# A change to a kernel

A Trainium2 kernel in raw Bass. Each change is traced through the code before it is run; then its result is given, and at the end why.

## The inputs

From the reference program:

~~~python
kernel_name = 'mk_gnn_resnorm_d1_gnn_r32_ce6c53'
~~~

The reference program's inputs, by name, type and shape:

~~~text
x: float32 [3125, 128]
src: int32 [53125]
dst: int32 [53125]
edge_attr_64: float32 [53125, 64]
L0_gnn_u: float32 [1, 4]
L0_gnn_W1: float32 [192, 128]
L0_gnn_b1: float32 [128]
L0_gnn_g1: float32 [128]
L0_gnn_be1: float32 [128]
L0_gnn_W2: float32 [256, 256]
L0_gnn_b2: float32 [256]
L0_gnn_g2: float32 [256]
L0_gnn_be2: float32 [256]
L0_gnn_Wl: float32 [256, 128]
L0_gnn_bl: float32 [128]
~~~

## The kernel

This version passes the check below. Parts that the changes do not touch are left out, as marked.

~~~python
from contextlib import ExitStack
import concourse.bass as bass
from concourse import mybir
F32 = mybir.dt.float32
BF16 = mybir.dt.bfloat16
I32 = mybir.dt.int32
ALU = mybir.AluOpType
ACT = mybir.ActivationFunctionType
AX_X = mybir.AxisListType.X
P = 128
EPS = 1e-5
TINY = 1e-20
TILES = 4
GROUP = TILES * P
U = 4
KEEP = 3
WIN = 64
BEYOND = 64
WIDE = 256
EARLY = 3
QUAD = 32
def gnn_kernel(nc, E, x, xt, src, dst, dst_rows, ea, W1, b1, g1, be1, W2, b2, g2, be2, Wl, bl, out):
    N, F = x.shape
    NI, FE = ea.shape[0], ea.shape[1] // 2
    H2 = W2.shape[1] // P
    NT = 25
    PN = N // NT
    NG = NI * U
    assert F == P and FE * 2 == P and NT * PN == N and H2 == 2
    assert (NG - 1) * GROUP < E <= NG * GROUP
    YROWS = 25 * P
    NB = (N + WIDE) // WIDE
    NAGG = NB * WIDE
    assert NAGG >= N + WIN and NI % 2 == 0
    CH = 4 * PN
    CHUNKS = [(c, min(CH, N - c)) for c in range(0, N, CH)]
    NC = len(CHUNKS)
    DVE_MEAN = 2
    DVE_RELU = 4
    DVE_NORM = [0, 0, 0, 0, 2, 2, 1]
    BATCH = [(t, min(4, NT - t)) for t in range(0, NT, 4)]
    XLOADS = [BATCH[0:1], BATCH[1:2], BATCH[2:4], BATCH[4:]]
    YSAVES = [BATCH[0:2], BATCH[2:4], BATCH[4:6], BATCH[6:]]
    ytab = nc.dram_tensor("ytab", (YROWS, F), F32, kind="Internal").ap()
    h2x_dram = nc.dram_tensor("h2x_dram", (P, H2, N), F32, kind="Internal").ap()
    spill = nc.dram_tensor("spill", (NI, P, TILES * F), F32, kind="Internal").ap()
    rc_dram = nc.dram_tensor("rc_dram", (N,), F32, kind="Internal").ap()
    hot_dram = nc.dram_tensor("hot_dram", (NI, P, U * TILES * WIN), BF16, kind="Internal").ap()
    ctx = ExitStack()
    with ctx:
        def sb(name, shape, dt=F32):
            return ctx.enter_context(nc.sbuf_tensor(name, shape, dt))
        def pb(name, shape):
            return ctx.enter_context(nc.psum_tensor(name, shape, F32))
        def sem(name):
            return ctx.enter_context(nc.semaphore(name))
        GF = TILES * F
# ... lines 58 to 71 left out
        agg = sb("agg", [P, NAGG])
# ... lines 73 to 78 left out
        w1e = sb("w1e", [P, 2, F])
        iota = sb("iota", [P, WIN])
# ... lines 81 to 87 left out
        RCN = NI // 2 - 5
        XTP = NT // RCN
        RCP = 5
        RCW = N // RCP
        CUTS = [(0, PN // 16 * 16), (PN // 16 * 16, PN)]
        NODEIN = 16 * ((H2 + len(CUTS)) * (RCN + 1) + 3 + 3 * H2)
        TAB = 16 * (len(CUTS) * len(YSAVES) + 1)
# ... lines 95 to 97 left out
        giota = hotb[:, :, :].rearrange("p q w -> p (q w)").bitcast(F32)
        at = NI * KEEP * GF
        def tail(n):
            nonlocal at
            at -= n
            return res[:, at:at + n]
        xt0 = tail(N)
        ysb = tail(NT * F)
        dsti = tail(TILES * NG)
        drow = tail(GROUP)
        drowb = tail(P)
        drowf = tail(GROUP)
        rowst = tail(4)
        lows = tail(NG)[0:1, :]
# ... lines 112 to 116 left out
        def head(n):
            nonlocal near
            near += n
            return res[:, near - n:near]
# ... lines 121 to 138 left out
        XP = 10
        XW = XP * NT
        XN = PN // XP
        XLAST = (PN - XN * XP) * NT
        w2x = agg[:, 0:H2 * P]
        h2x = agg[:, 3 * GF:3 * GF + H2 * XW]
        xgt = [agg[:, (1 + k) * GF:(2 + k) * GF] for k in range(2)]
        assert H2 * XW <= 512 and XLAST and XN % 2 == 0 and XN + 1 <= (NI * KEEP * GF - N) // (KEEP * GF) - 1
        psT = [pb(f"psT{i}", [P, 512]) for i in range(2)]
        psH = [pb(f"psH{i}", [P, GF]) for i in range(2)]
        psC = [pb(f"psC{i}", [P, GF]) for i in range(2)]
        psS = pb("psS", [P, 512])
        psX = pb("psX", [P, 512])
        psA = [psH[0], psH[1], psC[0], psC[1]]
        psP = [psH[0], psH[1], psT[0], psC[1]]
        gram = psT[0][:, F:2 * F]
        negu = psX[:, 0:F].unsqueeze(1).broadcast_to([P, TILES, F])
        COLS = [(k, min(512, NAGG - k)) for k in range(0, NAGG, 512)]
        psK = [psT[1], psC[0], psH[0]]
        assert NG <= P and WIN * U <= 512
        BANK = [psT[0], psT[1], psS] + psA
        s_x = [sem(f"x_loaded{k}") for k in range(len(XLOADS))]
        s_w1x = sem("w1x_loaded")
        s_w = sem("w_loaded")
        s_rows = sem("dst_loaded")
        s_src = sem("src_loaded")
        s_cols = sem("cols_loaded")
        s_ident = sem("ident_ready")
        s_pool = sem("pool_chain")
        s_wsgn = sem("w1_signed")
        s_dv = sem("dve_chain")
        s_rowf = sem("rows_as_float")
        s_rowt = sem("rows_turned")
# ... lines 172 to 182 left out
        gathered = [[sem(f"gathered{p}_{i}") for i in range(U)] for p in range(2)]
# ... lines 184 to 186 left out
        h_ready = sem("h_ready")
# ... lines 188 to 253 left out
        def c(i, n=1):
            return col[:, i:i + n]
        def resg(i, q):
            return res[:, bass.ds((i * KEEP + q) * GF, GF)]
        def slot(i, par, q):
            return resg(i, q) if q < KEEP else away[par]
        def tiles(g):
            return g.rearrange("p (j f) -> p j f", j=TILES)
        def first(i, q, back_by):
            return isinstance(i, int) and U * i + q < back_by
        def normalise(act, b, zv, zov):
            t0, n = BATCH[b]
            act.wait_ge(s_ln, b + 1)
            for t in range(t0, t0 + n - DVE_NORM[b]):
                act.activation(zov[:, t, :], zv[:, t, :], ACT.Identity, bias=nm3[0:PN, t:t + 1],
                               scale=rs3[0:PN, t:t + 1]).then_inc(s_zo, 1)
        def counts_out(q):
            q.dma_start(cntc[0:PN, :], cnt[0:1, 0:N]).then_inc(s_cc, 16)
        def counts_to_dram(q):
            q.wait_ge(s_rc, 2)
            q.dma_start(rc_dram.rearrange("(p t) -> p t", t=NT), cntc[0:PN, :]).then_inc(s_rcd, 16)
        def counts_back(q, k):
            if k == 0:
                q.wait_ge(s_rcd, 16)
                q.wait_ge(agg_set, 2)
            cut = slice(k * RCW, (k + 1) * RCW)
            q.dma_start(cnt[:, cut], rc_dram[cut].partition_broadcast(P)).then_inc(s_rcb, 16)
        def invert_counts(dve):
            dve.wait_ge(s_cc, 16)
            dve.tensor_scalar(cntc[0:PN, :], cntc[0:PN, :], 1.0, None, ALU.max).then_inc(s_rc, 1)
            dve.wait_ge(s_rc, 1)
            dve.reciprocal(cntc[0:PN, :], cntc[0:PN, :]).then_inc(s_rc, 1)
        def general(dve, resg):
# ... lines 287 to 295 left out
            dve.tensor_tensor(loc[:, :, :], loc[:, :, :],
                              psT[0][:, 0:NG].unsqueeze(1).broadcast_to([P, TILES, NG]), ALU.add).then_inc(g_iota, 1)
            with dve.Fori(0, NI) as i:
                for q in range(U):
# ... lines 300 to 306 left out
                    with dve.Fori(0, NB) as b:
# ... lines 308 to 312 left out
                        dve.wait_ge(g_hot, NB * g + b + 1)
                        dve.tensor_scalar(now, now, float(WIDE), None, ALU.add).then_inc(g_iota, 1)
                        dve.wait_ge(g_summed, NB * g + b + 1)
                        a = agg[:, bass.ds(b * WIDE, WIDE)]
                        n = cnt[:, bass.ds(b * WIDE, WIDE)]
                        dve.tensor_tensor(a, a, psH[0][:, 0:WIDE], ALU.add)
                        dve.tensor_tensor(n, n, psH[1][:, 0:WIDE], ALU.add).then_inc(g_added, 1)
                        dve.wait_ge(g_added, NB * g + b + 1)
            none = res[:, NI * KEEP * GF - NAGG:NI * KEEP * GF]
            dve.tensor_scalar(none, cnt[:, :], 0.0, None, ALU.is_equal).then_inc(g_added, 1)
            dve.wait_ge(g_added, NB * NG + 1)
            dve.sem_inc(s_masked, 1)
# ... lines 325 to 331 left out
        def _(sp):
# ... lines 333 to 338 left out
            sp.wait_ge(s_w, 1)
            sp.dma_start(w1e[0:FE, 0, :], W1[F:F + FE, :]).then_inc(s_cols, 16)
            sp.dma_start(w1e[FE:P, 1, :], W1[F:F + FE, :]).then_inc(s_cols, 16)
            sp.dma_start(w2x, W2[0:F, :]).then_inc(s_cols, 16)
            for k, v in ((C_G, g1), (C_BE, be1), (C_B1, b1)):
                sp.dma_start(c(k), v.rearrange("(p a) -> p a", a=1)).then_inc(s_cols, 16)
            sp.wait_ge(s_zr, 1)
            sp.dma_start(ytab[N:YROWS, :], zeros[0:YROWS - N, :]).then_inc(s_tab, 16)
            def load_ea(i, half):
                if not first(i, 0, U):
                    sp.wait_ge(prod_ready, U * (i - 1) + 2 * half + 2)
                at = slice(half * 4 * P, (half + 1) * 4 * P)
                sp.dma_start(eat[:, at], ea[bass.ds(i, 1), :, at].rearrange("i p e -> (i p) e")
                             ).then_inc(ea_loaded[half], 16)
            def spill_out(i, par):
                sp.wait_ge(h_ready, U * i + U)
                sp.dma_start(spill[bass.ds(i, 1), :, :].rearrange("a p f -> (a p) f"), away[par]).then_inc(spilled[par], 16)
            for half in range(2):
                load_ea(0, half)
# ... lines 358 to 366 left out
            for k, v in enumerate((g2, be2, b2)):
                for h in range(H2):
                    sp.dma_start(k2[:, 2 * k + h:2 * k + h + 1],
                                 v[h * P:(h + 1) * P].rearrange("(p a) -> p a", a=1)).then_inc(s_nodein, 16)
            for half in range(2):
                load_ea(1, half)
            with sp.Fori(0, NI // 2 - 1) as k:
                for par in range(2):
                    i = 2 * k + par
                    load_ea(i + 2, 0)
                    spill_out(i, par)
                    load_ea(i + 2, 1)
            spill_out(NI - 2, 0)
            sp.wait_ge(s_wide, 1)
            wide = sp.value_load(rowi[0:1, 0:1], min_val=0, max_val=N)
            def load_hot(i, par):
                sp.dma_start((hotb, hotb2)[par][:, :, :].rearrange("p q w -> p (q w)"),
                             hot_dram[bass.ds(i, 1), :, :].rearrange("a p w -> (a p) w")
                             ).then_inc(hot_back[par], 16)
            def load_back(i):
                sp.wait_ge(m_ready, U * i + 1)
                sp.sem_inc(slot_passed, 1)
                sp.wait_ge(reload, 16 * (i + 1))
                sp.sem_inc(slot_passed, 1)
                sp.dma_start(resg(i, 0), spill[bass.ds(i + 1, 1), :, :].rearrange("a p f -> (a p) f")
                             ).then_inc(reload, 16)
            h2v = h2.rearrange("p (h t c) -> p h t c", h=H2, t=NT)
            xnv2 = xn[0:PN, :].rearrange("p (t f) -> p t f", t=NT)
            def load_nodes(k, half):
                for h in range(H2 if half == 0 else 0):
                    sp.dma_start(h2v[:, h, bass.ds(k * XTP, XTP), :],
                                 h2x_dram[:, h, bass.ds(k * XTP * PN, XTP * PN)].rearrange("p (t c) -> p t c", c=PN)
                                 ).then_inc(s_nodein, 16)
                if half == 1:
                    for a, b in CUTS:
                        sp.dma_start(xnv2[a:b, bass.ds(k * XTP, XTP), :],
                                     x[bass.ds(k * XTP * PN, XTP * PN), :].rearrange("(t p) f -> p t f", p=PN)[a:b]
                                     ).then_inc(s_nodein, 16)
            def load_rest():
                for h in range(H2):
                    sp.dma_start(h2v[:, h, RCN * XTP:NT, :],
                                 h2x_dram[:, h, RCN * XTP * PN:N].rearrange("p (t c) -> p t c", c=PN)
                                 ).then_inc(s_nodein, 16)
                for a, b in CUTS:
                    sp.dma_start(xnv2[a:b, RCN * XTP:NT, :],
                                 x[RCN * XTP * PN:N, :].rearrange("(t p) f -> p t f", p=PN)[a:b]).then_inc(s_nodein, 16)
            def load_weights():
                sp.dma_start(w2, W2[F:2 * F, :]).then_inc(s_nodein, 16)
                sp.dma_start(wl.rearrange("p (k c) -> p k c", k=H2), Wl.rearrange("(k p) c -> p k c", k=H2)
                             ).then_inc(s_nodein, 16)
                sp.dma_start(blr[0:PN, :], bl.partition_broadcast(PN)).then_inc(s_nodein, 16)
            sp.wait_ge(spilled[0], 8 * NI)
            sp.wait_ge(hot_saved, 16 * NI)
# ... lines 420 to 425 left out
            with sp.If(wide < WIN):
                load_back(0)
                sp.wait_ge(cnt_whole, len(COLS))
                counts_out(sp)
                def load_step(i, par):
                    sp.wait_ge(hotf_ready, U * (i - 1))
                    sp.sem_inc(slot_passed, 1)
                    load_hot(i, par)
                    load_back(i - 1)
# ... lines 435 to 468 left out
            for b, (t, n) in enumerate(BATCH):
# ... lines 470 to 473 left out
                for c0, c1 in CUTS:
                    sp.dma_start(ov[c0:c1, t:t + n, :], zov[c0:c1, t:t + n, :]).then_inc(s_out, 16)
            sp.wait_ge(s_out, 16 * len(CUTS) * len(BATCH))
        @block.gpsimd
        def _(pool):
            pool.memset(ident[:, :], 0.0).then_inc(s_pool, 1)
            pool.wait_ge(s_pool, 1)
            pool.affine_select(out=ident[:, :], in_=ident[:, :], compare_op=ALU.not_equal, fill=1.0, base=0,
                               pattern=[[-1, P]], channel_multiplier=1).then_inc(s_ident, 1)
            pool.memset(zeros, 0.0).then_inc(s_zr, 1)
            pool.iota(iota[:, :], [[1, WIN]], base=0, channel_multiplier=0,
                      allow_small_or_imprecise_dtypes=True)
            pool.memset(onesb[:, :], 1.0)
            pool.memset(onesf, 1.0).then_inc(s_onesf, 1)
            pool.memset(ones[:, :], 1.0)
            pool.memset(epsc[:, :], EPS)
            pool.drain().then_inc(s_set, 1)
            def gather_x(q):
                rows = slot(0, 0, q)
                for j in range(TILES):
                    pool.indirect_dma_start(
                        rows[:, j * F:(j + 1) * F], None, x,
                        bass.IndirectOffsetOnAxis(ap=srci[:, j, q:q + 1], axis=0)
                    ).then_inc(x_gathered[q], 16)
            def gather(i, q):
                g = U * i + q
                if i >= 2:
                    pool.wait_ge(h_ready, g - 2 * U + 1)
                if q == KEEP and i >= 2:
                    pool.wait_ge(spilled[i % 2], 16 * (i // 2))
                    pool.wait_ge(sq_summed, g - 2 * U + 1)
                if (i + 1) * KEEP * GF > NI * KEEP * GF - N and q == 0:
                    pool.wait_ge(x_ps, XN + 1)
                rows = res[:, (i * KEEP + q) * GF:(i * KEEP + q + 1) * GF] if q < KEEP else away[i % 2]
                for j in range(TILES):
                    pool.indirect_dma_start(
                        rows[:, j * F:(j + 1) * F], None, ytab,
                        bass.IndirectOffsetOnAxis(ap=srci[:, j, g:g + 1], axis=0)
                    ).then_inc(gathered[i % 2][q], 16)
            pool.wait_ge(s_src, 16)
            for q in range(EARLY):
                if q == EARLY - 1:
                    pool.wait_ge(s_yps, len(BATCH))
                gather_x(q)
            pool.wait_ge(s_tab, TAB)
# ... lines 519 to 522 left out
            def add_window(i, q):
                g = U * i + q
                base = nc.values_load(basei[0:1, bass.ds(g, 1)], engines=(mybir.EngineType.Pool,), min_val=0,
                                      max_val=N, skip_runtime_bounds_check_because="dst holds node numbers")
                pool.wait_ge(wsum_ready, g + 1)
                if not first(i, q, 1):
                    pool.wait_ge(agg_added, g)
                w = agg[:, bass.ds(base, WIN)]
                pool.tensor_tensor(w, w, wsum[:, q, :], ALU.add).then_inc(agg_added, 1)
            pool.wait_ge(s_wide, 1)
            wide = pool.value_load(rowi[0:1, 0:1], min_val=0, max_val=N)
# ... lines 534 to 550 left out
        def _(pe):
            pe.wait_ge(s_ident, 1)
            def spread_bases():
                pe.wait_ge(s_rowf, 2)
                pe.matmul(psT[0][:, 0:NG], drowb[0:NG, :], ident[0:NG, 0:NG], start=True, stop=True)
                pe.transpose(psT[1][0:1, 0:NG], rowst[0:NG, 2:3], ident[0:NG, 0:NG]).then_inc(s_rowt, 1)
            xtv = xt0.rearrange("f (t p) -> f t p", t=NT)
            LISTS = len(BATCH) - 1
# ... lines 559 to 567 left out
                    last = pe.matmul(psH[b % 2][0:PN, t * F:(t + 1) * F], xtv[:, t0 + t, :], w1x[:, :],
                                     start=True, stop=True)
                last.then_inc(s_yps, 1)
            pe.wait_ge(s_idx, 1)
            pe.wait_ge(s_set, 1)
            pe.wait_ge(s_wsgn, 2)
            def product(i, q):
                g = U * i + q
                if q % 2 == 0:
                    pe.wait_ge(ea_loaded[q // 2], 16 * (i + 1))
                pe.wait_ge(h_ready, g - U + 1)
                for b in range(2):
                    last = pe.matmul(psP[q][:, b * 2 * F:(b + 1) * 2 * F], ea_cols(q, b),
                                     w1e[:, :, :].rearrange("p a f -> p (a f)"), start=True, stop=True)
                last.then_inc(prod_ready, 1)
            def ea_cols(q, b):
                at = (q * 2 + b) * P
                return eat[:, at:at + P]
            def turn_first(q):
                if q < EARLY:
                    pe.wait_ge(x_gathered[q], 64)
                    if q >= 2:
                        pe.wait_ge(xg_copied, q - 1)
                    for j in range(TILES):
                        last = pe.transpose(psC[q % 2][:, j * P:(j + 1) * P], slot(0, 0, q)[:, j * F:(j + 1) * F],
                                            ident[:, :])
                    last.then_inc(xg_turned, 1)
            def product_first(q):
                if q % 2 == 0:
                    pe.wait_ge(ea_loaded[q // 2], 16)
                if q == 0:
                    pe.wait_ge(s_ysb, len(BATCH))
                if q == 2:
                    pe.wait_ge(s_idx, 1)
                for b in range(2):
                    last = pe.matmul(psP[q][:, b * 2 * F:(b + 1) * 2 * F], ea_cols(q, b),
                                     w1e[:, :, :].rearrange("p a f -> p (a f)"), start=(b == 0), stop=(q >= EARLY and b == 1))
                if q < EARLY:
                    pe.wait_ge(xg_copied, q + 1)
                    for j in range(TILES):
                        last = pe.matmul(psP[q][:, j * F:(j + 1) * F], xgt[q % 2][:, j * P:(j + 1) * P], w1x[:, :],
                                         start=False, stop=(j == TILES - 1))
                last.then_inc(prod_ready, 1)
            def counts(i):
                pe.wait_ge(hotb_ready, U * (i + 1))
                if not (isinstance(i, int) and i == 0):
                    pe.wait_ge(cnt_placed, i)
                for j in range(TILES):
                    last = pe.matmul(psC[0][:, 0:U * WIN].rearrange("p (q w) -> p q w", q=U), onesb[:, :],
                                     hotb[:, :, j * WIN:(j + 1) * WIN], start=(j == 0), stop=(j == TILES - 1))
                last.then_inc(cnt_ps, 1)
            def x_product(k, n):
                if not (isinstance(k, int) and k == 0):
                    pe.wait_ge(x_out, H2 * k)
                for h in range(H2):
                    last = pe.matmul(psT[1][:, h * XW:h * XW + n * NT].rearrange("o (p t) -> o p t", t=NT), w2x[:, h * P:(h + 1) * P],
                                     xtv[:, :, bass.ds(k * XP, n)].rearrange("f t p -> f p t"), start=True, stop=True)
                last.then_inc(x_ps, 1)
            def edge_step(i):
                for q in range(U):
                    product(i, q)
                counts(i)
            turn_first(0)
            for q in range(U):
                if q < U - 1:
                    turn_first(q + 1)
                product_first(q)
            counts(0)
            x_product(0, XP)
            edge_step(1)
            with pe.Fori(2, XN + 1) as i:
                x_product(i - 1, XP)
                edge_step(i)
            x_product(XN, PN - XN * XP)
            with pe.Fori(XN + 1, NI) as i:
                edge_step(i)
            pe.wait_ge(cnt_placed, NI)
            pe.wait_ge(s_onesf, 1)
            pe.wait_ge(x_out, H2 * (XN + 1))
            pe.wait_ge(h_ready, NG - U + 1)
            for n, (c0, cw) in enumerate(COLS):
                if n >= len(psK):
                    pe.wait_ge(cnt_whole, n - len(psK) + 1)
                pe.matmul(psK[n % len(psK)][:, 0:cw], onesf, cnt[:, c0:c0 + cw], start=True, stop=True
                          ).then_inc(cnt_summed, 1)
            for k in range(2):
                pe.wait_ge(s_folded, k + 1)
                pe.matmul(psT[0][:, k:k + 1], folded[k], ones[:, :], start=(k == 0), stop=False)
            pe.wait_ge(h_ready, NG)
            for j in range(TILES):
                h = away[1][:, j * F:(j + 1) * F]
# ... lines 659 to 661 left out
            pe.wait_ge(s_uin, 1)
            pe.matmul(psX[:, 0:F], onesf, work[:, 3, 0:F], start=True, stop=True).then_inc(s_ups, 1)
            pe.wait_ge(s_wide, 1)
            wide = pe.value_load(rowi[0:1, 0:1], min_val=0, max_val=N)
            def window_sum(i, q):
                g = U * i + q
                pe.wait_ge(m_ready, g + 1)
                pe.wait_ge(hotf_ready, g + 1)
                if not first(i, q, 4):
                    pe.wait_ge(wsum_ready, g - 3)
                for j in range(TILES):
                    n = min(WIN + BEYOND, (TILES - j) * WIN)
                    last = pe.matmul(psA[q][:, 0:n], mx[:, q, j * F:(j + 1) * F], hotf[:, q, j * WIN:j * WIN + n],
                                     start=(j == 0), stop=(j == TILES - 1))
                last.then_inc(summed, 1)
            pe.wait_ge(cnt_whole, len(COLS))
            with pe.If(wide < WIN):
                for q in range(U):
# ... lines 680 to 683 left out
            with pe.Else():
                pe.wait_ge(g_base, 1)
                pe.matmul(psT[0][:, 0:NG], work[0:1, 3, F:2 * F], work[0:1, 2, 0:NG], start=True,
                          stop=True).then_inc(g_base, 1)
                with pe.Fori(0, NG) as g:
                    with pe.Fori(0, NB) as b:
# ... lines 690 to 704 left out
            for k, (n, h) in enumerate(prods):
# ... lines 706 to 710 left out
                if k >= len(BANK):
                    pe.wait_ge(s_h2, k - len(BANK) + 1)
                pe.matmul(BANK[k % len(BANK)][:, 0:cw], w2[:, h * P:(h + 1) * P], agg[:, c0:c0 + cw], start=True,
                          stop=True).then_inc(s_h2ps, 1)
            def bias(b):
                for t in range(BATCH[b][1]):
                    pe.matmul(BANK[b][0:PN, t * F:(t + 1) * F], ident[0:PN, 0:PN], blr[0:PN, :], start=(t == 0),
                              stop=False)
            pe.wait_ge(s_h2, len(prods))
            pe.wait_ge(s_nodein, NODEIN)
            for b in range(4):
                bias(b)
            assert len(BATCH) <= len(BANK)
            for b, (t0, n) in enumerate(BATCH):
                pe.wait_ge(s_h2r, b + 1 if b < DVE_RELU else H2 * (b + 1) - DVE_RELU)
                pe.wait_ge(s_h2rd, min(b + 1, DVE_RELU))
                for t in range(n):
# ... lines 728 to 736 left out
        def _(act):
            act.dma_start(gbc, g1.partition_broadcast(P)).then_inc(s_w1x, 16)
            act.dma_start(srci[:, :, :], src).then_inc(s_src, 16)
            act.dma_start(w1x[:, :], W1[0:F, :]).then_inc(s_w1x, 16)
            act.dma_start(drow[0:NG, :].bitcast(I32), dst_rows).then_inc(s_rows, 16)
            act.dma_start(dsti.bitcast(I32).rearrange("p (j g) -> p j g", j=TILES), dst).then_inc(s_rows, 16)
            for b, (t, n) in enumerate(BATCH):
                act.wait_ge(s_yps, b + 1)
                act.activation(ysb[0:PN, t * F:(t + n) * F], psH[b % 2][0:PN, 0:n * F], ACT.Copy).then_inc(s_ysb, 1)
            def x_rows_out(q):
                act.wait_ge(xg_turned, q + 1)
                if q >= 2:
                    act.wait_ge(prod_ready, q - 1)
                act.activation(xgt[q % 2], psC[q % 2][:, :], ACT.Copy).then_inc(xg_copied, 1)
            def squares(i, q):
                g = U * i + q
                act.wait_ge(h_ready, g + 1)
                if not first(i, q, U):
                    act.wait_ge(sq_summed, g if q == 0 else g - U + 1)
                act.activation(sq[q], resg(i, q), ACT.Square).then_inc(sq_ready, 1)
            def hot_out(i):
                act.wait_ge(hotb_ready, U * i + U)
                act.dma_start(hot_dram[bass.ds(i, 1), :, :].rearrange("a p w -> (a p) w"),
                              hotb[:, :, :].rearrange("p q w -> p (q w)")).then_inc(hot_saved, 16)
            def x_product_out(k, n):
                act.wait_ge(x_ps, k + 1)
                if not (isinstance(k, int) and k == 0):
                    act.wait_ge(x_saved, 16 * k)
                for h in range(H2):
                    act.activation(h2x[:, h * XW:h * XW + n * NT], psT[1][:, h * XW:h * XW + n * NT], ACT.Copy).then_inc(x_out, 1)
                act.wait_ge(x_out, H2 * (k + 1))
                act.dma_start(h2x_dram[:, :, bass.ds(k * XW, n * NT)],
                              h2x.rearrange("p (h c) -> p h c", h=H2)[:, :, 0:n * NT]).then_inc(x_saved, 16)
            def whole_counts(n):
                c0, cw = COLS[n]
                act.wait_ge(cnt_summed, n + 1)
                act.activation(cnt[:, c0:c0 + cw], psK[n % len(psK)][:, 0:cw], ACT.Copy).then_inc(cnt_whole, 1)
            def edge_step(i, k=None, n=XP):
                for q in range(KEEP):
                    if isinstance(i, int) and i == 0 and q + 1 < EARLY:
                        x_rows_out(q + 1)
                    squares(i, q)
                    if q == 0 and k is not None:
                        x_product_out(k, n)
                hot_out(i)
# ... lines 782 to 800 left out
            def mark_edgeless(half):
                if half == 0:
                    act.wait_ge(cnt_whole, len(COLS))
                    act.wait_ge(x_saved, 16 * (XN + 1))
                cut = slice(half * NAGG // 2, (half + 1) * NAGG // 2)
                act.activation(agg[:, cut], cnt[:, cut], ACT.Relu, bias=ones[:, :], scale=-1.0).then_inc(agg_set, 1)
# ... lines 807 to 813 left out
            def hot_rows(i, q, par, uses):
                g = U * i + q
                if q == 0:
                    act.wait_ge(hot_back[par], 16 * uses)
                if not first(i, q, 4):
                    act.wait_ge(summed, g - 3)
                act.activation(hotf[:, q, :], (hotb, hotb2)[par][:, q, :], ACT.Copy).then_inc(hotf_ready, 1)
            def window_out(i, q):
                g = U * i + q
                act.wait_ge(summed, g + 1)
                if not first(i, q, 4):
                    act.wait_ge(agg_added, g - 3)
                act.activation(wsum[:, q, :], psA[q][:, 0:WIN], ACT.Copy).then_inc(wsum_ready, 1)
            def spread_step(i, par, uses):
                for q in range(U):
                    hot_rows(i, q, par, uses)
                    if q >= 2:
                        window_out(i, q - 2)
                    elif not (isinstance(i, int) and i == 0):
                        window_out(i - 1, q + 2)
# ... lines 834 to 857 left out
            def relu(n):
                c0, cw = CHUNKS[n]
                for h in range(H2 if n >= DVE_RELU else 1):
                    act.activation(h2r[:, h * N + c0:h * N + c0 + cw], h2[:, h * N + c0:h * N + c0 + cw], ACT.Relu,
                                   bias=colh[:, 12 + h:13 + h], scale=colh[:, 10 + h:11 + h]).then_inc(s_h2r, 1)
# ... lines 863 to 872 left out
        def _(dve):
            chain = [0]
            def link(ins):
                chain[0] += 1
                ins.then_inc(s_dv, 1)
                dve.wait_ge(s_dv, chain[0])
            dve.memset(w1e[:, :, :], 0.0).then_inc(s_w, 1)
            dve.memset(cnt[:, :], 0.0)
            dve.wait_ge(s_w1x, 32)
# ... lines 882 to 888 left out
            link(dve.tensor_reduce(rowst[0:NG, 1:2], drowf[0:NG, :], AX_X, ALU.max))
            dve.tensor_copy(drowb[0:NG, :], rowst[0:NG, 0:1].broadcast_to([NG, P])).then_inc(s_rowf, 1)
            dve.tensor_tensor(rowst[0:NG, 2:3], rowst[0:NG, 1:2], rowst[0:NG, 0:1], ALU.subtract).then_inc(s_rowf, 1)
            dve.wait_ge(s_cols, 16 * 6)
# ... lines 893 to 916 left out
            def onehot_b(i, q):
                g = U * i + q
                if q == 0 and not first(i, 0, U):
                    dve.wait_ge(cnt_ps, i)
                    dve.wait_ge(hot_saved, 16 * i)
                dve.tensor_tensor(hotb[:, q, :].rearrange("p (j w) -> p j w", j=TILES),
                                  iota[:, :].unsqueeze(1).broadcast_to([P, TILES, WIN]),
                                  loc[:, :, bass.ds(g, 1)].broadcast_to([P, TILES, WIN]), ALU.is_equal).then_inc(hotb_ready, 1)
            def make_h(i, par, nth, q):
                g = U * i + q
                dve.wait_ge(prod_ready, g + 1)
                if isinstance(i, int) and i == 0 and q < EARLY:
                    dve.tensor_copy(slot(i, par, q), psP[q][:, :]).then_inc(h_ready, 1)
                    return
                dve.wait_ge(gathered[par][q], 64 * (nth - 1) if par == 0 and q < EARLY else 64 * nth)
                dve.tensor_tensor(slot(i, par, q), psP[q][:, :], slot(i, par, q), ALU.add).then_inc(h_ready, 1)
            def sum_h(i, par, q):
                g = U * i + q
                dve.wait_ge(h_ready, g + 1)
                if not first(i, q, 1):
                    dve.wait_ge(h_summed, g)
                dve.tensor_tensor(psS[:, :], slot(i, par, q), psS[:, :], ALU.add).then_inc(h_summed, 1)
            def sum_sq(i, par, q):
                g = U * i + q
                if q < KEEP:
                    dve.wait_ge(sq_ready, KEEP * i + q + 1)
                    s = sq[q]
                else:
                    s = sq[0]
                    dve.wait_ge(sq_summed, g)
                    dve.tensor_tensor(s, slot(i, par, q), slot(i, par, q), ALU.mult).then_inc(sq_own, 1)
                    dve.wait_ge(sq_own, i + 1)
                if q < KEEP and not first(i, q, 1):
                    dve.wait_ge(sq_summed, g)
                dve.tensor_tensor(psX[:, :], s, psX[:, :], ALU.add).then_inc(sq_summed, 1)
            def fold(k, ps):
                dve.tensor_reduce(folded[k], ps[:, :].rearrange("p (j f) -> p f j", j=TILES), AX_X, ALU.add
                                  ).then_inc(s_folded, 1)
            def place_counts(i):
                bases = [nc.values_load(basei[0:1, bass.ds(U * i + q, 1)], engines=(mybir.EngineType.DVE,),
                                        min_val=0, max_val=N,
                                        skip_runtime_bounds_check_because="dst holds node numbers") for q in range(U)]
                dve.wait_ge(cnt_ps, i + 1)
                if not (isinstance(i, int) and i == 0):
                    dve.wait_ge(cnt_placed, i)
                for q in range(U):
                    r = QUAD * q
                    last = dve.tensor_copy(cnt[r:r + 1, bass.ds(bases[q], WIN)],
                                           psC[0][r:r + 1, q * WIN:(q + 1) * WIN])
                last.then_inc(cnt_placed, 1)
            def edge_step(i, par, nth):
                for q in range(U):
                    make_h(i, par, nth, q)
                    if q < U - 1:
                        onehot_b(i, q + 1)
                    else:
                        onehot_b(i + 1, 0)
                    sum_h(i, par, q)
                    if q == U - 1:
                        place_counts(i)
                    sum_sq(i, par, q)
            def last_step(i, par, nth):
                for q in range(U):
                    make_h(i, par, nth, q)
                    if q == U - 1:
                        break
                    for k in range(1, U if q == 0 else 0):
                        onehot_b(i, k)
                    sum_h(i, par, q)
                    if q == 0:
                        place_counts(i)
                    if q == U - 2:
                        dve.wait_ge(h_summed, NG - 1)
                        fold(0, psS)
                    sum_sq(i, par, q)
                    if q == U - 2:
                        dve.wait_ge(sq_summed, NG - 1)
                        fold(1, psX)
            dve.wait_ge(s_set, 1)
            dve.wait_ge(s_idx, 1)
            onehot_b(0, 0)
            edge_step(0, 0, 1)
            edge_step(1, 1, 1)
            with dve.Fori(1, NI // 2 - 1) as k:
                for par in range(2):
                    edge_step(2 * k + par, par, k + 1)
            edge_step(NI - 2, 0, NI // 2)
            last_step(NI - 1, 1, NI // 2)
            def bn(ins):
                bnc[0] += 1
                ins.then_inc(s_bn1, 1)
                dve.wait_ge(s_bn1, bnc[0])
            bnc = [0]
# ... lines 1010 to 1028 left out
            def maxes(i, q):
                g = U * i + q
                if not first(i, q, 4):
                    dve.wait_ge(summed, g - 3)
                if q < KEEP:
                    hin = resg(i, q)
                else:
                    dve.wait_ge(reload, 16 * (i + 1))
                    hin = back if isinstance(i, int) and i == 0 else resg(i - 1, 0)
                dve.tensor_tensor(tiles(mx[:, q, :]), tiles(hin), negu, ALU.max).then_inc(m_ready, 1)
            def sum_step(i):
                for q in range(U):
                    maxes(i, q)
# ... lines 1042 to 1046 left out
            with dve.If(wide < WIN):
                sum_step(0)
                dve.wait_ge(agg_set, 2)
                dve.tensor_scalar(agg[:, :], agg[:, :], c(C_U), -1.0, ALU.mult, ALU.mult).then_inc(agg_set, 1)
                sum_step(1)
                invert_counts(dve)
# ... lines 1053 to 1064 left out
            for n, (c0, cw) in enumerate(CHUNKS):
                for h in range(H2):
                    k = H2 * n + h
                    dve.wait_ge(s_h2ps, k + 1)
                    hc = h2[:, h * N + c0:h * N + c0 + cw]
                    dve.tensor_tensor(hc, BANK[k % len(BANK)][:, 0:cw], hc, ALU.add).then_inc(s_h2, 1)
                dve.wait_ge(s_h2, H2 * n + 1)
                dve.bn_stats(bsv[:, n, :], h2[:, c0:c0 + cw]).then_inc(s_h2st, 1)
# ... lines 1073 to 1081 left out
            def b2n(ins):
                bn2[0] += 1
                ins.then_inc(s_bn2, 1)
                dve.wait_ge(s_bn2, bn2[0])
# ... lines 1086 to 1114 left out
            def out_relu(b):
                t0, n = BATCH[b]
                dve.wait_ge(s_ops, b + 1)
                dve.scalar_tensor_tensor(out=z[0:PN, t0 * F:(t0 + n) * F], in0=BANK[b][0:PN, 0:n * F], scalar=0.0,
                                         in1=xn[0:PN, t0 * F:(t0 + n) * F], op0=ALU.max, op1=ALU.add).then_inc(s_z, 1)
            def row_stats(b):
                t0, n = BATCH[b]
                dve.wait_ge(s_z, b + 1)
                for t in range(t0, t0 + n):
                    ins = dve.bn_stats(b3[:, t, :], zv[:, t, :])
                ins.then_inc(s_rst, 1)
            def join_stats(b):
                t0, n = BATCH[b]
                dve.wait_ge(s_rst, b + 1)
                for t in range(t0, t0 + n):
                    ins = dve.bn_aggr(m3[:, t, :], b3[:, t, :])
                ins.then_inc(s_rag, 1)
            def rstd(b):
                t0, n = BATCH[b]
                dve.wait_ge(s_sqrt3, b + 1)
                dve.reciprocal(rs3[0:PN, t0:t0 + n], rs3[0:PN, t0:t0 + n]).then_inc(s_rs, 1)
            def shift(b):
                t0, n = BATCH[b]
                dve.wait_ge(s_rs, b + 1)
                dve.scalar_tensor_tensor(out=nm3[0:PN, t0:t0 + n], in0=m3[:, t0:t0 + n, 0], scalar=-1.0,
                                         in1=rs3[0:PN, t0:t0 + n], op0=ALU.mult, op1=ALU.mult).then_inc(s_ln, 1)
            zov = zo[0:PN, :].rearrange("p (t f) -> p t f", t=NT)
            def normalise_last(b):
                t0, n = BATCH[b]
                dve.wait_ge(s_ln, b + 1)
                for t in range(t0 + n - DVE_NORM[b], t0 + n):
                    dve.tensor_scalar(zov[:, t, :], zv[:, t, :], rs3[0:PN, t:t + 1], nm3[0:PN, t:t + 1], ALU.mult,
                                      ALU.add).then_inc(s_zod, 1)
            NBT = len(BATCH)
            for b in range(NBT + 2):
# ... lines 1150 to 1157 left out
_INS = ['x', 'src', 'dst', 'edge_attr_64', 'L0_gnn_W1', 'L0_gnn_b1', 'L0_gnn_g1', 'L0_gnn_be1', 'L0_gnn_W2',
        'L0_gnn_b2', 'L0_gnn_g2', 'L0_gnn_be2', 'L0_gnn_Wl', 'L0_gnn_bl']
def kernel(**inputs):
# ... lines 1161 to 1166 left out
    x, src, dst, ea = (given[name] for name in _INS[:4])
    N, F = x.shape
    E, FE = ea.shape
    NT = 25
    NG = -(-E // GROUP)
    def whole_groups(a, fill):
        return np.concatenate([a, np.full((NG * GROUP - E,) + a.shape[1:], fill, a.dtype)])
    src, dst, ea = whole_groups(src, N), whole_groups(dst, N), whole_groups(ea, 0)
    laid = {
        'x': x,
        'x_turned': x.reshape(N // NT, NT, F).transpose(2, 1, 0),
        'src': src.reshape(NG, P, TILES).transpose(1, 2, 0),
        'dst': dst.reshape(NG, P, TILES).transpose(1, 2, 0),
        'dst_rows': dst.reshape(NG, GROUP),
        'edge_attr': ea.reshape(NG // U, U, P, 2, 2, FE).transpose(0, 4, 5, 1, 3, 2).reshape(NG // U, 2 * FE, U * 2 * P),
    }
    laid.update((name, given[name]) for name in _INS[4:])
    for name, a in laid.items():
        a = np.ascontiguousarray(a)
        arrays[f"in_{name}"] = a
        args.append(nc.dram_tensor(f"in_{name}", a.shape, mybir.dt.from_np(a.dtype), kind="ExternalInput").ap())
    shape = inputs['x'].shape
    args.append(nc.dram_tensor("out_dram", shape, F32, kind="ExternalOutput").ap())
# ... lines 1190 to 1193 left out
~~~

## The check

Each version is built for the chip and then run in the instruction-level simulator with its race detector on. The run must end, and the outputs must be finite and agree with the reference within bounds. A version can fail by a data race, a semaphore race, a deadlock, NaN or inf, wrong values, a read of memory that it has not written, or a refusal by the build. The simulator fills memory that was never written with NaN and refuses most reads of bytes that still belong to an earlier tile.

## Change 1, to the kernel above

~~~diff
--- before.py
+++ after.py
@@ -19,7 +19,9 @@
 WIDE = 256
 EARLY = 3
 QUAD = 32
-def gnn_kernel(nc, E, x, xt, src, dst, dst_rows, ea, W1, b1, g1, be1, W2, b2, g2, be2, Wl, bl, out):
+ROWS0 = 2
+ROWS1 = 22
+def gnn_kernel(nc, E, x, xt, src, src_rows, dst, dst_rows, ea, W1, b1, g1, be1, W2, b2, g2, be2, Wl, bl, out):
     N, F = x.shape
     NI, FE = ea.shape[0], ea.shape[1] // 2
     H2 = W2.shape[1] // P
@@ -101,8 +103,13 @@
             nonlocal at
             at -= n
             return res[:, at:at + n]
+        ysb = tail(NT * F)
+        NR = ROWS1 - ROWS0
+        srcb = tail(NR * P)
+        nodeid = tail(NT)
+        TAB0 = at
         xt0 = tail(N)
-        ysb = tail(NT * F)
+        XT0 = at
         dsti = tail(TILES * NG)
         drow = tail(GROUP)
         drowb = tail(P)
@@ -143,7 +150,12 @@
         w2x = agg[:, 0:H2 * P]
         h2x = agg[:, 3 * GF:3 * GF + H2 * XW]
         xgt = [agg[:, (1 + k) * GF:(2 + k) * GF] for k in range(2)]
-        assert H2 * XW <= 512 and XLAST and XN % 2 == 0 and XN + 1 <= (NI * KEEP * GF - N) // (KEEP * GF) - 1
+        assert H2 * XW <= 512 and XLAST and XN % 2 == 0 and XN + 1 <= XT0 // (KEEP * GF) - 1
+        NODECUT = [(0, 7), (7, 13), (13, 19), (19, NT)]
+        nhot = [agg[:, H2 * P:H2 * P + 7 * P], agg[:, 3 * GF + H2 * XW:3 * GF + H2 * XW + 7 * P]]
+        assert ROWS0 % 2 == 0 and ROWS1 * KEEP * GF <= TAB0 and H2 * P + 7 * P <= 3 * GF and ROWS0 < XN < ROWS1
+        def noded(i):
+            return ROWS0 <= i < ROWS1
         psT = [pb(f"psT{i}", [P, 512]) for i in range(2)]
         psH = [pb(f"psH{i}", [P, GF]) for i in range(2)]
         psC = [pb(f"psC{i}", [P, GF]) for i in range(2)]
@@ -162,6 +174,11 @@
         s_w = sem("w_loaded")
         s_rows = sem("dst_loaded")
         s_src = sem("src_loaded")
+        s_node = sem("node_numbers_ready")
+        s_srcb = sem("src_rows_spread")
+        s_srcf = sem("src_rows_as_float")
+        nhot_ready = sem("node_onehots_ready")
+        nhot_used = sem("node_onehots_used")
         s_cols = sem("cols_loaded")
         s_ident = sem("ident_ready")
         s_pool = sem("pool_chain")
@@ -370,6 +387,8 @@
                                  v[h * P:(h + 1) * P].rearrange("(p a) -> p a", a=1)).then_inc(s_nodein, 16)
             for half in range(2):
                 load_ea(1, half)
+            sp.dma_start(srcb.bitcast(I32), src_rows.rearrange("k p -> (k p)").partition_broadcast(P)
+                         ).then_inc(s_srcb, 16)
             with sp.Fori(0, NI // 2 - 1) as k:
                 for par in range(2):
                     i = 2 * k + par
@@ -483,6 +502,8 @@
             pool.memset(zeros, 0.0).then_inc(s_zr, 1)
             pool.iota(iota[:, :], [[1, WIN]], base=0, channel_multiplier=0,
                       allow_small_or_imprecise_dtypes=True)
+            pool.iota(nodeid, [[1, NT]], base=0, channel_multiplier=NT,
+                      allow_small_or_imprecise_dtypes=True).then_inc(s_node, 1)
             pool.memset(onesb[:, :], 1.0)
             pool.memset(onesf, 1.0).then_inc(s_onesf, 1)
             pool.memset(ones[:, :], 1.0)
@@ -502,10 +523,12 @@
                 if q == KEEP and i >= 2:
                     pool.wait_ge(spilled[i % 2], 16 * (i // 2))
                     pool.wait_ge(sq_summed, g - 2 * U + 1)
-                if (i + 1) * KEEP * GF > NI * KEEP * GF - N and q == 0:
+                if (i + 1) * KEEP * GF > XT0 and q == 0:
                     pool.wait_ge(x_ps, XN + 1)
+                if (i + 1) * KEEP * GF > TAB0 and q == 0:
+                    pool.wait_ge(nhot_used, len(NODECUT) * NR)
                 rows = res[:, (i * KEEP + q) * GF:(i * KEEP + q + 1) * GF] if q < KEEP else away[i % 2]
-                for j in range(TILES):
+                for j in range(1 if noded(i) and q == KEEP else 0, TILES):
                     pool.indirect_dma_start(
                         rows[:, j * F:(j + 1) * F], None, ytab,
                         bass.IndirectOffsetOnAxis(ap=srci[:, j, g:g + 1], axis=0)
@@ -571,15 +594,23 @@
             pe.wait_ge(s_idx, 1)
             pe.wait_ge(s_set, 1)
             pe.wait_ge(s_wsgn, 2)
-            def product(i, q):
+            def product(i, q, more=False):
                 g = U * i + q
                 if q % 2 == 0:
                     pe.wait_ge(ea_loaded[q // 2], 16 * (i + 1))
                 pe.wait_ge(h_ready, g - U + 1)
                 for b in range(2):
                     last = pe.matmul(psP[q][:, b * 2 * F:(b + 1) * 2 * F], ea_cols(q, b),
-                                     w1e[:, :, :].rearrange("p a f -> p (a f)"), start=True, stop=True)
+                                     w1e[:, :, :].rearrange("p a f -> p (a f)"), start=(b == 0 or not more),
+                                     stop=not more)
                 last.then_inc(prod_ready, 1)
+            def node_rows(i, b):
+                t0, t1 = NODECUT[b]
+                pe.wait_ge(nhot_ready, len(NODECUT) * (i - ROWS0) + b + 1)
+                for t in range(t0, t1):
+                    last = pe.matmul(psP[KEEP][:, 0:F], nhot[b % 2][0:PN, (t - t0) * P:(t - t0 + 1) * P],
+                                     ysb[0:PN, t * F:(t + 1) * F], start=False, stop=(t == NT - 1))
+                last.then_inc(nhot_used, 1)
             def ea_cols(q, b):
                 at = (q * 2 + b) * P
                 return eat[:, at:at + P]
@@ -623,9 +654,12 @@
                     last = pe.matmul(psT[1][:, h * XW:h * XW + n * NT].rearrange("o (p t) -> o p t", t=NT), w2x[:, h * P:(h + 1) * P],
                                      xtv[:, :, bass.ds(k * XP, n)].rearrange("f t p -> f p t"), start=True, stop=True)
                 last.then_inc(x_ps, 1)
-            def edge_step(i):
+            def edge_step(i, this_noded, last_noded):
                 for q in range(U):
-                    product(i, q)
+                    product(i, q, this_noded and q == KEEP)
+                    if last_noded and q < 2:
+                        for b in (2 * q, 2 * q + 1):
+                            node_rows(i - 1, b)
                 counts(i)
             turn_first(0)
             for q in range(U):
@@ -634,13 +668,19 @@
                 product_first(q)
             counts(0)
             x_product(0, XP)
-            edge_step(1)
-            with pe.Fori(2, XN + 1) as i:
-                x_product(i - 1, XP)
-                edge_step(i)
+            for i in range(1, ROWS0 + 1):
+                edge_step(i, noded(i), noded(i - 1))
+                x_product(i, XP)
+            with pe.Fori(ROWS0 + 1, XN) as i:
+                edge_step(i, True, True)
+                x_product(i, XP)
+            edge_step(XN, True, True)
             x_product(XN, PN - XN * XP)
-            with pe.Fori(XN + 1, NI) as i:
-                edge_step(i)
+            with pe.Fori(XN + 1, ROWS1) as i:
+                edge_step(i, True, True)
+            edge_step(ROWS1, False, True)
+            with pe.Fori(ROWS1 + 1, NI) as i:
+                edge_step(i, False, False)
             pe.wait_ge(cnt_placed, NI)
             pe.wait_ge(s_onesf, 1)
             pe.wait_ge(x_out, H2 * (XN + 1))
@@ -922,14 +962,34 @@
                 dve.tensor_tensor(hotb[:, q, :].rearrange("p (j w) -> p j w", j=TILES),
                                   iota[:, :].unsqueeze(1).broadcast_to([P, TILES, WIN]),
                                   loc[:, :, bass.ds(g, 1)].broadcast_to([P, TILES, WIN]), ALU.is_equal).then_inc(hotb_ready, 1)
-            def make_h(i, par, nth, q):
+            def make_h(i, par, nth, q, node=False):
                 g = U * i + q
                 dve.wait_ge(prod_ready, g + 1)
                 if isinstance(i, int) and i == 0 and q < EARLY:
                     dve.tensor_copy(slot(i, par, q), psP[q][:, :]).then_inc(h_ready, 1)
                     return
-                dve.wait_ge(gathered[par][q], 64 * (nth - 1) if par == 0 and q < EARLY else 64 * nth)
+                if q < KEEP:
+                    dve.wait_ge(gathered[par][q], 64 * (nth - 1) if par == 0 and q < EARLY else 64 * nth)
+                elif node:
+                    dve.wait_ge(gathered[par][q], 64 + 48 * (nth - 1))
+                else:
+                    dve.wait_ge(gathered[par][q], sum(48 if noded(m) else 64 for m in range(par, i + 1, 2)))
+                if node and q == KEEP:
+                    h = slot(i, par, q)
+                    dve.wait_ge(nhot_used, len(NODECUT) * (i - ROWS0 + 1))
+                    dve.tensor_tensor(h[:, F:GF], psP[q][:, F:GF], h[:, F:GF], ALU.add)
+                    dve.tensor_copy(h[:, 0:F], psP[q][:, 0:F]).then_inc(h_ready, 1)
+                    return
                 dve.tensor_tensor(slot(i, par, q), psP[q][:, :], slot(i, par, q), ALU.add).then_inc(h_ready, 1)
+            def node_onehots(i, b):
+                n = len(NODECUT) * (i - ROWS0) + b
+                t0, t1 = NODECUT[b]
+                if not (isinstance(i, int) and n < 2):
+                    dve.wait_ge(nhot_used, n - 1)
+                dve.tensor_tensor(nhot[b % 2][0:PN, 0:(t1 - t0) * P].rearrange("p (t e) -> p t e", t=t1 - t0),
+                                  srcb[0:PN, bass.ds((i - ROWS0) * P, P)].unsqueeze(1).broadcast_to([PN, t1 - t0, P]),
+                                  nodeid[0:PN, t0:t1].unsqueeze(2).broadcast_to([PN, t1 - t0, P]), ALU.is_equal
+                                  ).then_inc(nhot_ready, 1)
             def sum_h(i, par, q):
                 g = U * i + q
                 dve.wait_ge(h_ready, g + 1)
@@ -964,9 +1024,12 @@
                     last = dve.tensor_copy(cnt[r:r + 1, bass.ds(bases[q], WIN)],
                                            psC[0][r:r + 1, q * WIN:(q + 1) * WIN])
                 last.then_inc(cnt_placed, 1)
-            def edge_step(i, par, nth):
+            def edge_step(i, par, nth, node):
                 for q in range(U):
-                    make_h(i, par, nth, q)
+                    make_h(i, par, nth, q, node)
+                    if node and q < 2:
+                        for b in (2 * q, 2 * q + 1):
+                            node_onehots(i, b)
                     if q < U - 1:
                         onehot_b(i, q + 1)
                     else:
@@ -995,12 +1058,19 @@
             dve.wait_ge(s_set, 1)
             dve.wait_ge(s_idx, 1)
             onehot_b(0, 0)
-            edge_step(0, 0, 1)
-            edge_step(1, 1, 1)
-            with dve.Fori(1, NI // 2 - 1) as k:
+            edge_step(0, 0, 1, False)
+            dve.wait_ge(s_srcb, 16)
+            dve.wait_ge(s_node, 1)
+            dve.tensor_copy(srcb[0:PN, :], srcb[0:PN, :].bitcast(I32)).then_inc(s_srcf, 1)
+            dve.wait_ge(s_srcf, 1)
+            edge_step(1, 1, 1, False)
+            edge_step(2, 0, 2, True)
+            edge_step(3, 1, 2, True)
+            with dve.Fori(ROWS0 // 2 + 1, ROWS1 // 2) as k:
                 for par in range(2):
-                    edge_step(2 * k + par, par, k + 1)
-            edge_step(NI - 2, 0, NI // 2)
+                    edge_step(2 * k + par, par, k + 1, True)
+            for i in range(ROWS1, NI - 1):
+                edge_step(i, i % 2, i // 2 + 1, False)
             last_step(NI - 1, 1, NI // 2)
             def bn(ins):
                 bnc[0] += 1
@@ -1176,6 +1246,7 @@
         'x': x,
         'x_turned': x.reshape(N // NT, NT, F).transpose(2, 1, 0),
         'src': src.reshape(NG, P, TILES).transpose(1, 2, 0),
+        'src_rows': src.reshape(NG // U, U, P, TILES)[ROWS0:ROWS1, KEEP, :, 0],
         'dst': dst.reshape(NG, P, TILES).transpose(1, 2, 0),
         'dst_rows': dst.reshape(NG, GROUP),
         'edge_attr': ea.reshape(NG // U, U, P, 2, 2, FE).transpose(0, 4, 5, 1, 3, 2).reshape(NG // U, 2 * FE, U * 2 * P),
~~~

### Trace

1. Diff, hunk by hunk.
 - Constants `ROWS0 = 2`, `ROWS1 = 22`; new argument `src_rows`.
 - Tail of `res`: `ysb`, `srcb` (20·128 = 2560), `nodeid` (25), then mark `TAB0`, `xt0`, mark `XT0`, then `dsti` and the rest, lower than before.
 - `NODECUT`, `nhot[0..1]` in `agg`, asserts, `noded`. Five semaphores.
 - SP: broadcast load of `srcb`. Pool: iota into `nodeid`; gather gets two guards and skips j = 0 for noded q = 3.
 - PE: `product(more)`, `node_rows`, new `edge_step` arguments, loops resplit.
 - DVE: `make_h` counts and split add, `node_onehots`, cast of `srcb`, loops resplit.
 - Host: the `src_rows` array.

2. Sizes. `ROWS1 * KEEP * GF <= TAB0` is 33792 <= 1536·NI − 3200 − 2560 − 25. NI is even, so NI >= 26; NI = 26 gives TAB0 = 34151. `GF` is 512, and `XLAST` nonzero with XN even allows PN = 125, N = 3125, XN = 12 as a sample. Then XT0 = 31026, 31026 // 1536 − 1 = 19 >= 13. The other assert: 256 + 896 = 1152 <= 1536, and 2 < 12 < 22. NAGG = 3328; `nhot[1]` is 2036..2932, inside `agg`. No new SBUF tensor is added.

3. Is the one-hot the right permutation? `x_turned` makes xt0[f, t, p] = x[p·25 + t], so ysb[p, t] is y of node 25p + t. `iota(nodeid, [[1, NT]], channel_multiplier=NT)` gives 25p + t. `srci[p, j, g]` is src[512g + 4p + j]; `[ROWS0:ROWS1, KEEP, :, 0]` gives group 4i+3, partition p, j = 0, stored at (i−2)·128 + p. The matmul gives out[e, f] = sum over p, t of nhot[p, t, e]·ysb[p, t, f], landing in columns 0:F, the tile j = 0. The remaining gather is exactly `range(1, TILES)`. Numbers stay under 2^24. Argument order x, x_turned, src, src_rows, dst matches the signature. Correct.

4. Who writes the new operands before their first read? `srcb`: the SP DMA adds 16 to `s_srcb`; DVE waits 16, casts in place (same bytes, same element size), and waits `s_srcf`. `nodeid`: Pool iota, `s_node` waited. `ysb`: ACT, with PE waiting `s_ysb` >= len(BATCH) in `product_first(0)`. SP issues the load after prod_ready 4, which PE reaches in step 0 without DVE's cast. No stall there.

5. Do later gathers overwrite the tables? Gather i = 20 has 21·1536 = 32256 > 31026 and waits x_ps 13, so `xt0` is read out. Gather 21 ends at 33792, below 34151. Gather 22 has 35328 > 34151 and waits nhot_used 80 = 4·20. Each nhot_used follows nhot_ready, which follows the DVE reads of `srcb` and `nodeid`; the PE reads of `ysb` precede it too. The ytab stores are covered by `s_tab`. `dsti` and its neighbours down to `lows` now start at column 29350, step 19; gather 19 waits on h_ready of step 17, long after DVE made the indices. Lines 112 to 116 and the head buffers are not printed.

6. Does `nhot` collide inside `agg`? `nhot[0]` 256..1152 overlaps `xgt` 512..1536. `xgt` is last read in `product_first(2)`; DVE has passed prod_ready 3 before step 2. `w2x` 0..256 and `h2x` 1536..2036 are disjoint from both. The final `mark_edgeless` write waits cnt_whole, downstream of PE matmuls issued after all node rows, and matmuls complete in order.

7. Double buffer counts. Step 2: b = 0, 1 skip the wait; b = 2 (n = 2) waits nhot_used 1, the use of buffer 0; b = 3 waits 2. Step 3: n = 4 waits 3, which is b = 2 of step 2. Step 21, b = 3: n = 79 waits 78, the b = 1 use. Two uses back is n − 1 completions each time.

8. Does the new circle DVE → PE → DVE close into a deadlock? make_h(i,3) waits nhot_used 4(i−1), made in PE step i+1 after product(i+1,0) and product(i+1,1). Those need h_ready 4i+1 and 4i+2, made earlier by DVE, and ea half 0 of i+1, loaded after prod_ready 4i+2. Node one-hots 0,1 follow make_h(i,0); 2,3 follow make_h(i,1) and need only node_rows(i,0) and (i,1), which PE runs before product(i+1,1). PE's counts(i) before that needs onehot_b(i,3), issued at q = 2, and cnt_placed i from step i−1.

9. What about x_product(i) ahead of step i+1? It waits x_out 2i, so ACT must have run x_product_out(i−1). The ACT calls are in lines left out. The former PE order also put x_product(i) before product(i+1,0), so an ACT placement past squares(i+1,0) would already have locked up. Placement in ACT step i needs only squares(i,0), from make_h(i,0). That is before make_h(i,3), so there is no cycle. Step 12 then x_product(12) then 13 keeps the same order.

10. Last noded step: PE `edge_step(22, False, True)` runs node_rows(21). Pool's gather 22 is held until then, and nothing in node_rows(21) needs gather 22, since product(22,1) waits h_ready 86 = make_h(21,1). It closes.

11. PSUM. psP[3] is psC[1], its own bank; counts uses psC[0], x_product psT[1]. product with more: b = 0 `start=True` clears the bank's bits, b = 1 with start False overwrites clear bits; node_rows adds to 0:F where the bits are set. The Trainium skill's PSUM page gives just this rule for first_mm. The final t = 24 has stop=True. DVE reads the bank only after nhot_used, and product(i+1,3) waits h_ready 4i+4. No engine pair shares the bank at once.

12. Gather counts. Step 2: 64 + 48 = 112, waits 64 + 48·1. Step 4, k = 2, nth = 3: 160 = 64 + 96. Step 21, k = 10, nth = 11: 64 + 480. Step 22: 64 + 10·48 + 64 by the sum, with a Python int i. For q < KEEP nothing changed. The next gather of that parity waits for this h_ready, so no other increment fills the count.

13. Is the un-gathered 0:F part of `away` ordered against the spill of i−2? The copy runs after the gathered wait; those gathers were issued after Pool's `spilled` and `sq_summed` waits. The split add carries no increment of its own, but the following copy on the same in-order engine does, the same form as `place_counts`.

14. Loop coverage. DVE: 0,1,2,3, then k = 2..10 gives 4..21, then 22..24, then last 25. PE: 1,2, 3..11, 12, 13..21, 22, 23..25. Both are complete. Remaining risk: the builder's handling of `64 + 48 * (nth - 1)` with a loop value and the extra unrolled register loads, neither of which shows a fault in print.

15. Forecast: the riskiest new access is the gather into the old `ysb`/`srcb` columns at step 22, closed by `pool.wait_ge(nhot_used, len(NODECUT) * NR)`. Next is the late accumulation into psC[1], closed by make_h's nhot_used wait. No fault stands in the printed lines, so the version should pass.

Verdict before the run: it passes the check (chance of passing: 82 in 100).

### Result

The version deadlocked.

~~~text
DeadlockException: Deadlock detected!
simulate(): machine quiescent with 8 timeline(s) still parked — deadlock:
  Core 0: PE waits for DVE, DVE waits for PE.
  The program has branches, so an instruction said to be still to come may never run.
  Core 0: PE is stuck at I-2236 (EventSemaphore, just before kernel.py:647): hotb_ready (Sem153) is 10 and must be >= 12. DVE I-3551 (TensorTensor, kernel.py:962) would add 1, but comes 2 instructions after I-3548, where DVE is stuck; 29 more instructions would add to it.
  Core 0: DVE is stuck at I-3548 (TensorTensor, kernel.py:989): node_onehots_used (Sem112) is 0 and must be >= 1. PE I-2274 (Matmult, kernel.py:611) would add 1, but comes 20 instructions after I-2236, where PE is stuck; 15 more instructions would add to it.
  Core 0: ACT is stuck at I-2955 (RegisterAlu, just before kernel.py:796): h_ready (Sem145) is 10 and must be >= 11. DVE I-3560 (TensorTensor, kernel.py:983) would add 1, but comes 8 instructions after I-3548, where DVE is stuck; 29 more instructions would add to it.
  Core 0: SP is stuck at I-5084 (FusedRegOps, just before kernel.py:368): ea_product_ready (Sem131) is 12 and must be >= 14. PE I-2260 (Matmult, kernel.py:603) would add 1, but comes 12 instructions after I-2236, where PE is stuck; 19 more instructions would add to it.
  Core 0: PL is stuck at I-739 (RegisterMove, just before kernel.py:532): h_ready (Sem145) is 10 and must be >= 11. DVE I-3560 (TensorTensor, kernel.py:983) would ad
~~~

## Why change 1 failed

Another version passed the same check. Against the failing version:

~~~diff
--- before.py
+++ after.py
@@ -660,13 +660,13 @@
                     if last_noded and q < 2:
                         for b in (2 * q, 2 * q + 1):
                             node_rows(i - 1, b)
-                counts(i)
+                    if q == 2:
+                        counts(i - 1)
             turn_first(0)
             for q in range(U):
                 if q < U - 1:
                     turn_first(q + 1)
                 product_first(q)
-            counts(0)
             x_product(0, XP)
             for i in range(1, ROWS0 + 1):
                 edge_step(i, noded(i), noded(i - 1))
@@ -681,6 +681,7 @@
             edge_step(ROWS1, False, True)
             with pe.Fori(ROWS1 + 1, NI) as i:
                 edge_step(i, False, False)
+            counts(NI - 1)
             pe.wait_ge(cnt_placed, NI)
             pe.wait_ge(s_onesf, 1)
             pe.wait_ge(x_out, H2 * (XN + 1))
~~~

The rule comes from the code and the message: each engine runs its waits in program order, so two engines that each hold back the other's increment stop.

On DVE, `onehot_b(0, 0)` plus four one-hots in each of steps 0 and 1 give `hotb_ready` 9. `onehot_b(2, 1)` makes it 10. After `make_h(2, 1)` comes `node_onehots(2, 2)`, with n = 2, so `dve.wait_ge(nhot_used, n - 1)` needs 1. `onehot_b(2, 2)` and `onehot_b(2, 3)`, which would bring 12, stand behind it.

On PE, `edge_step(2, ...)` ends in `counts(2)`, whose `pe.wait_ge(hotb_ready, U * (i + 1))` needs 12. The first `node_rows(2, 0)` belongs to `edge_step(3, ...)`, behind that wait. Hence I-2236 at 10 of 12 and I-3548 at 0 of 1. ACT, SP and PL only follow.

The repair puts `counts(i - 1)` at `q == 2`, after all four `node_rows(i - 1, b)`, and adds `counts(NI - 1)` to keep the total. This cures the cycle. Before the change DVE had no `nhot_used` wait, so `onehot_b(2, 3)` was always reached.

A chip would hang too (not run): the Trainium skill's page on debugging hangs lists unsatisfiable semaphore waits, and its TensorE page lets only LDWEIGHTS move ahead while matmuls stay in order.

The trace in hindsight. Step 8 went wrong. It wrote that "counts(i) before that needs onehot_b(i,3), issued at q = 2", and also that one-hots 2 and 3 need `node_rows(i, 0)` and `node_rows(i, 1)`. It never joined the two. It assumed that `onehot_b(i, 3)` is free to run, although `node_onehots(i, 2)` is issued at q = 1, earlier on the same DVE stream, and waits for PE work behind `counts(i)`. Listing DVE's step 2 beside PE's steps 2 and 3, with `hotb_ready` at 10, would have shown the cycle from the printed lines.

Step 7 had the right number, `nhot_used` 1 for n = 2, but checked only buffer reuse. Step 10 repeats the error: it says that `node_rows(21)` closes, looking at gather 22 and `product(22, 1)` but not at `counts(21)` before them. Step 15's forecast falls with these. No second fault was named.

To carry over. When a change adds a buffer-reuse wait on one engine and defers the work that releases it to the next iteration on another, write both engines' instruction orders side by side and check that no wait ahead of the release needs an increment behind the new wait.
